# A change to a kernel

A Trainium2 kernel in Tile. Each change is traced through the code before it is run; then its result is given, and at the end why.

## The inputs

The reference program's inputs, by name, type and shape:

~~~text
x: float32 [4, 256, 256]
ctx_512: float32 [4, 64, 64]
g_xattn: float32 [4]
g_ffn: float32 [4]
L0_xattn_Wq: float32 [2048, 256]
L0_xattn_w_kc_q: float32 [16, 128, 192]
L0_xattn_w_kc_kv: float32 [16, 128, 64]
L0_xattn_W_qr: float32 [16, 192, 64]
L0_xattn_W_kr: float32 [16, 64, 64]
L0_xattn_Wo: float32 [256, 2048]
L0_ffn_gate_w: float32 [16, 256]
L0_ffn_gate_b: float32 [16]
L0_ffn_w1: float32 [16, 176, 256]
L0_ffn_b1: float32 [16, 176]
L0_ffn_w2: float32 [16, 256, 176]
L0_ffn_b2: float32 [16, 256]
L0_ffn_w3: float32 [16, 176, 256]
L0_ffn_b3: float32 [16, 176]
L0_ffn_ws1: float32 [352, 256]
L0_ffn_bs1: float32 [352]
L0_ffn_ws2: float32 [256, 352]
L0_ffn_bs2: float32 [256]
L0_ffn_ws3: float32 [352, 256]
L0_ffn_bs3: float32 [352]
L1_xattn_Wq: float32 [2048, 256]
L1_xattn_w_kc_q: float32 [16, 128, 192]
L1_xattn_w_kc_kv: float32 [16, 128, 64]
L1_xattn_W_qr: float32 [16, 192, 64]
L1_xattn_W_kr: float32 [16, 64, 64]
L1_xattn_Wo: float32 [256, 2048]
L1_ffn_w1: float32 [1024, 256]
L1_ffn_b1: float32 [1024]
L1_ffn_w2: float32 [256, 1024]
L1_ffn_b2: float32 [256]
L2_xattn_Wq: float32 [256, 256]
L2_xattn_Wkv_expand: float32 [512, 64]
L2_xattn_Wout: float32 [256, 256]
L2_ffn_weight: float32 [256, 256]
L2_ffn_bias: float32 [256]
L3_xattn_Wq: float32 [256, 256]
L3_xattn_Wkv_expand: float32 [512, 64]
L3_xattn_Wout: float32 [256, 256]
L3_ffn_gate_w: float32 [256, 8]
L3_ffn_w_gate_up: float32 [8, 256, 1024]
L3_ffn_w_down: float32 [8, 512, 256]
L3_ffn_shared_gate_up: float32 [256, 1024]
L3_ffn_shared_down: float32 [512, 256]
~~~

## The kernel

This version passes the check below. Parts that the changes do not touch are left out, as marked.

~~~python
from contextlib import ExitStack
from itertools import zip_longest
import numpy as np
import concourse.bass as bass
import concourse.tile as tile
from concourse import mybir
from concourse.masks import make_identity
from concourse._compat import with_exitstack
F32 = mybir.dt.float32
BF16 = mybir.dt.bfloat16
F16 = mybir.dt.float16
I32 = mybir.dt.int32
U32 = mybir.dt.uint32
AF = mybir.ActivationFunctionType
ALU = mybir.AluOpType
AX = mybir.AxisListType
P = 128
B, S, D = 4, 256, 256
T = B * S
NT = T // P
TH = 512
NG = T // TH
TPG = TH // P
L, DC = 64, 64
NH, DK, CQ, CQH, R = 16, 128, 192, 96, 64
NP = NH // 2
NQ = NH // 4
# ... lines 28 to 31 left out
ROUND = 12582912.0
# ... lines 33 to 38 left out
def _blocks(experts, keep):
    return (T * keep + experts * (P - 1)) // P
# ... lines 41 to 57 left out
def tile_flamingo(ctx: ExitStack, tc: tile.TileContext, a: dict, out: bass.AP):
    nc = tc.nc
    const = ctx.enter_context(tc.tile_pool(name="const", bufs=1))
    sb = ctx.enter_context(tc.tile_pool(name="sb", bufs=2))
    dram = ctx.enter_context(tc.tile_pool(name="dram", bufs=1, space=bass.MemoryType.DRAM))
    psum = ctx.enter_context(tc.tile_pool(name="psum", bufs=2, space=bass.MemoryType.PSUM))
    def ps_mm():
        return psum.tile([P, 512], F32, tag="mm", name="mm", bufs=4)
    def ps_wide():
        return psum.tile([P, 2, 512], F32, tag="wide", name="wide", bufs=2)
    def t4(shape, name, dtype=F32):
        return sb.tile(shape, dtype, tag="t4", name=name, bufs=6)
    def region(tag, cols, name):
        return sb.tile([P, cols], F32, tag=tag, name=name, bufs=1)
    class Carver:
        def __init__(self, *regions):
            self.left = list(regions)
        def __call__(self, shape, dtype=F32):
            n = int(np.prod(shape[1:]))
            words = n if dtype in (F32, I32) else (n + 1) // 2
            i = next(i for i, r in enumerate(self.left) if r.shape[1] >= words)
# ... lines 79 to 87 left out
    def small(shape, name, bufs=3, dtype=F32):
        return sb.tile(shape, dtype, tag=name, name=name, bufs=bufs)
# ... lines 90 to 105 left out
    ident = const.tile([P, P], F32, tag="ident", name="ident")
    make_identity(nc, ident)
    ones = const.tile([P, P], F32, tag="ones", name="ones")
# ... lines 109 to 128 left out
    block = take(NB0)
# ... lines 130 to 137 left out
    before = take(P, left16)
# ... lines 139 to 141 left out
    ident16 = const.tile([P, P], BF16, tag="ident16", name="ident16")
# ... lines 143 to 148 left out
    def whole(src, parts=P):
# ... lines 150 to 163 left out
    def head_attention(layer, quant):
        def pieces(w):
            made = whole(a[f"L{layer}_q_out"])(w)
# ... lines 167 to 187 left out
    at = [0, 0]
# ... lines 189 to 191 left out
            w = sb.tile([P, 2048], F32, tag="C", name=f"w_{name}", bufs=C_SLOTS)
# ... lines 193 to 197 left out
    def forward(n):
        for _ in range(min(n, len(waiting))):
            waiting.pop(0)[1]()
    def ready(name):
        while any(name == of for of, _ in waiting):
# ... lines 203 to 210 left out
        for name, parts, at, n in (("w13", P, 0, W0U), ("w2", R2, W0U, 2 * D)):
# ... lines 212 to 215 left out
    def load_experts3(lo, hi, after=None):
# ... lines 217 to 267 left out
        ps = ps_mm()
# ... lines 269 to 272 left out
        ps = ps_mm()
# ... lines 274 to 302 left out
    def tiled(rows, layer):
        order = "(p t) d -> p t d" if layer == 0 else "(t p) d -> p t d"
        return rows[:T].rearrange(order, t=NT)
# ... lines 306 to 308 left out
    def layernorm(g, scalar=False):
        mv = small([P, TPG, 2], "mv")
        for i in range(TPG):
            st = small([P, 6], "st")
            nc.vector.bn_stats(st, x[g * TPG + i])
            nc.vector.bn_aggr(mv[:, i, :], st)
        rstd = small([P, TPG], "rstd")
        nc.scalar.activation(rstd, mv[:, :, 1], AF.Sqrt, bias=eps)
        nc.vector.reciprocal(rstd, rstd)
        xn = []
        if scalar:
            shift = small([P, TPG], "shift")
            nc.vector.scalar_tensor_tensor(shift, mv[:, :, 0], -1.0, rstd, ALU.mult, ALU.mult)
        for i in range(TPG):
            n = sb.tile([P, D], F32, tag="xn", name="xn", bufs=6)
            if scalar:
                nc.scalar.activation(n, x[g * TPG + i], AF.Identity, bias=shift[:, i : i + 1], scale=rstd[:, i : i + 1])
                xn.append(n)
                continue
            kept["normal"] = nc.vector.tensor_scalar(
                n, x[g * TPG + i], mv[:, i, 0:1], rstd[:, i : i + 1], ALU.subtract, ALU.mult
            )
            xn.append(n)
        return xn
    def transposed(tiles, dtype=F32):
        xT = sb.tile([P, 2, TH], dtype, tag="xT", name="xT", bufs=2)
        for c in range(2):
            ps = ps_mm()
            for i, n in enumerate(tiles):
                nc.tensor.transpose(ps[:, i * P : (i + 1) * P], n[:, c * P : (c + 1) * P], ident)
            evacuate(xT[:, c, :], ps)
        return xT
    def normalised():
        out = []
        for g in range(NG):
            xn = layernorm(g)
            out.append((transposed(xn), xn))
        return out
    def mm2(ps, w, xT):
        for c in range(2):
            nc.tensor.matmul(ps, w(c), xT[:, c, :], start=(c == 0), stop=(c == 1))
    def exponentials(e, src):
        groups, n = e.shape[1], e.shape[2]
        mx = sb.tile([P, 16], F32, tag="mx", name="mx", bufs=3)[:, :groups]
        nc.vector.tensor_reduce(mx, src, AX.X, ALU.max)
        nc.vector.tensor_tensor(e, src, mx.unsqueeze(2).to_broadcast([P, groups, n]), ALU.subtract)
        nc.scalar.activation(e, e, AF.Exp)
    def weights(e):
        groups, n = e.shape[1], e.shape[2]
        sm = sb.tile([P, 16], F32, tag="sm", name="sm", bufs=3)[:, :groups]
        nc.vector.tensor_reduce(sm, e, AX.X, ALU.add)
        nc.vector.reciprocal(sm, sm)
        nc.gpsimd.tensor_tensor(e, e, sm.unsqueeze(2).to_broadcast([P, groups, n]), ALU.mult)
# ... lines 362 to 364 left out
    def transposed_pairs(e):
        aT = t4([P, NP, P], "attnT")
        ev = e.rearrange("p h l -> p (h l)")
        for half in range(2):
            ps = ps_mm()
            for i in range(4):
                pr = half * 4 + i
                nc.tensor.transpose(ps[:, i * P : (i + 1) * P], ev[:, pr * P : (pr + 1) * P], ident)
# ... lines 373 to 379 stand in the diff
            next(beside, None)
            if i < NT:
                made[i] = scores(i)
            if i >= 3:
                gated_add(i - 3, outs.pop(i - 3)[:, :D], gate)
            if 1 <= i <= NT:
                weights(made[i - 1])
            if 2 <= i < NT + 2:
                outs[i - 2] = attend(i - 2, made.pop(i - 2))
    def in_turn(n, first, second):
        pending = None
        for i in range(n):
            made = first(i)
            if pending is not None:
                second(i - 1, pending)
            pending = made
        second(n - 1, pending)
    def fold_scores0():
        wqk = region("wqk", 2048, "wqk0")
        wide = wqk[:, :1024].rearrange("p (f i s d) -> p f i s d", f=NQ, i=2, s=2)
# ... lines 400 to 402 left out
        for f2 in range(NQ // 2):
            wides = [ps_mm() for _ in range(2)]
            rests = [ps_mm() for _ in range(2)]
# ... lines 406 to 445 left out
    def fold_queries0(f):
        w = loaded[f"L0_qk{f}"]
        w_q = w[:, :1024].rearrange("k (h d) -> k h d", h=4)
        w_kc = w[:, 1024:1792].rearrange("k (h q) -> k h q", h=4)
        for c in range(2):
            for up in range(2):
                ps = ps_mm()
# ... lines 453 to 462 left out
                nc.scalar.copy(
# ... lines 464 to 471 left out
    def fold_output(w_kv, parts):
# ... lines 473 to 475 left out
        for part in parts:
            w_o, n, done = part()
# ... lines 478 to 508 left out
    def latent_attend(qcT, wvo, gate, swapped=False, beside=iter(())):
# ... lines 510 to 551 left out
    def attention0(gate):
        xT = [transposed(layernorm(0))]
# ... lines 554 to 600 left out
        def rest_to_latent(f):
            sums[f, 1] = [ps_mm() for _ in range(2)]
            qrs = [made.pop(6 * f + 2 + g) for g in range(NG)]
            for s in range(2):
                for g in range(NG):
# ... lines 606 to 617 left out
        def finished(f, g):
            for up, ps in enumerate(sums.pop((f, g))):
                last.append(nc.scalar.copy(qcT[g][:, 2 * f + up, :], ps))
        wide = None
        later = prepare()
        last: list = []
        output = fold_output(w_kv0, [lambda: (w_o0, NH, lambda: None)])
        for n in range(6 * NQ + 2):
            f, m = divmod(n, 6)
            if n == 2:
                xT.append(transposed(layernorm(1)))
            if f < NQ:
# ... lines 630 to 632 left out
                if m % 3 == 1 and f >= NQ - 2:
                    next(output)
# ... lines 635 to 642 left out
            if n >= 6:
                next(later, None)
        tanh = nc.scalar.activation(tg, gates, AF.Tanh)
        tc.add_manual_dep(
            tanh.ins,
            last[-1].ins.name,
            mybir.DependencyInfo(mybir.DependencyClass.NoSync, mybir.DependencyReason.SCHED_ONLY),
            reason="its table is that of the exponentials",
# ... lines 651 to 653 left out
        s2 = kept["s2"] = sb.tile([P, 768], F32, tag="hits", name="s2", bufs=1)
# ... lines 655 to 657 left out
            load_experts0(e, e + 4)
        latent_attend(qcT, wvo, gate, swapped=True)
        load_experts0(14, 16)
    def fold1():
        w_qr = ready("L1_qr")[:CQH].rearrange("q (s h r) -> q s h r", s=2, h=NH)
        inner = t4([P, NP, DK], "inner")
        for h8 in range(2):
            w_kcT = ready(f"L1_qk{h8}")[:CQH].rearrange("q (h s k) -> q h s k", h=NP, s=2)
            ps = ps_mm()
# ... lines 667 to 679 stand in the diff
        used("L1_qr")
        w_kr = ready("L1_kv")[:, NH * DC : NH * DC + NP * DC].rearrange("r (i d) -> r i d", i=NP)
        folded = t4([DK, NP, 2, DC], "folded")
        pss = [ps_mm() for _ in range(2)]
        for i in range(NP):
            for j, ps in enumerate(pss):
                rows = slice(j * R, (j + 1) * R)
                nc.tensor.matmul(
                    ps[:, i * DC : (i + 1) * DC], inner[rows, i, :], w_kr[rows, i, :], start=True, stop=True
                )
        for j, ps in enumerate(pss):
            evacuate(folded[:, :, j, :], ps.rearrange("k (i d) -> k i d", i=NP))
        folded = folded.rearrange("k i j d -> k (i j) d")
        yield
        weff = region("weff", 2048, "weff").rearrange("p (c n) -> p c n", c=2)
        for h8 in range(2):
            w_q = ready(f"L1_wq{h8}").rearrange("k (h d) -> k h d", h=NP)
            for c in range(2):
                ps = ps_mm()
# ... lines 699 to 704 left out
                        stop=True,
                    )
                evacuate(weff[:, c, h8 * 512 : (h8 + 1) * 512], ps)
                if c:
                    used(f"L1_wq{h8}")
                yield
        wvo = yield from fold_output(ready("L1_kv")[:, : NH * DC], streamed("L1_wo", 2048, NP))
        used("L1_kv")
        return weff, wvo
    def attention1(gate):
        weff, wvo = kept.pop("fold1")
        ternary = ternary1()
        qcT = latents()
        def queries(g):
            xn = layernorm(g)
            yield
            xT = transposed(xn)
            for pr in range(NP):
                ps = ps_mm()
                mm2(ps, lambda c: weff[:, c, pr * P : (pr + 1) * P], xT)
                evacuate(qcT[g][:, pr, :], ps)
                if pr % 4 == 3:
                    yield
        for _ in queries(0):
            pass
        latent_attend(qcT, wvo, gate, beside=zip_longest(queries(1), ternary))
        for _ in ternary:
            pass
    def keys_values(layer, kbd, vbd):
        kept[layer] = kbd, vbd = (
# ... lines 735 to 737 left out
        w_kv = loaded[f"L{layer}"][:DC, 1024:1536]
        nc.gpsimd.memset(vbd, 0.0)
        yield
        for half in range(2):
            ps = ps_mm()
            kT = ps[:, : B * L].rearrange("p (b l) -> p b l", b=B)
            nc.tensor.matmul(kT, w_kv[:, half * P : (half + 1) * P], ctxT[:, :, 0, :], start=True, stop=True)
            if layer == 3:
                for i in range(4):
                    nc.scalar.mul(kbd[:, half, :, i, :], kT, which[:, i : i + 1])
                yield
                continue
            for b in range(B):
                nc.vector.tensor_tensor(
                    kbd[:, half, b],
                    kT[:, b : b + 1, :].to_broadcast([P, 4, L]),
                    which.unsqueeze(2).to_broadcast([P, 4, L]),
                    ALU.mult,
                )
        for b in range(B):
            ps = ps_mm()
# ... lines 759 to 762 left out
            for j in range(2):
                rows = slice(j * L, (j + 1) * L)
                if layer == 3:
                    nc.scalar.copy(vbd[rows, b, :, j, :], psv[rows, :, j, :])
                else:
                    evacuate(vbd[rows, b, :, j, :], psv[rows, :, j, :])
            yield
    def attention23(layer, gate, beside):
        kbd, vbd = kept.pop(layer)
        w = loaded[f"L{layer}"]
# ... lines 773 to 775 left out
        def queries(g):
            xn = layernorm(g, layer == 3)
            yield
            xT = transposed(xn)
            yield
            pss = [ps_mm() for _ in range(2)]
            for half, ps in enumerate(pss):
                mm2(ps, lambda c: w_q[:, c, half * P : (half + 1) * P], xT)
            for half, ps in enumerate(pss):
                nc.scalar.mul(xT[:, half, :], ps, 0.25)
            qT.append(xT)
        for _ in queries(0):
            pass
        def scores(t):
            g, i = divmod(t, TPG)
# ... lines 791 to 840 left out
            cT = sb.tile([P, 2 * P], F32, tag="xn", name="ctxTok", bufs=6)
# ... lines 842 to 865 left out
        for _ in beside:
# ... lines 867 to 910 left out
    def placed(mask, n, keep, nb, stride, number, cut, keeping):
        repeated = t4([P, 1024], "repeated")
        places16 = repeated[:, :512].bitcast(F16).rearrange("p (q t) -> p q t", t=NT)
        blocks16 = repeated[:, 512:].bitcast(F16)[:, : nb * NT].rearrange("p (b t) -> p b t", t=NT)
        number16 = cut([P, NT], F16)
        nc.gpsimd.tensor_copy(places16, place.unsqueeze(2).to_broadcast([P, P, NT]))
        nc.gpsimd.tensor_copy(blocks16, block16[:, :nb].unsqueeze(2).to_broadcast([P, nb, NT]))
        nc.gpsimd.tensor_copy(number16, number)
        order = [cut([P, NT, 8 + n]) for _ in range(2)]
# ... lines 920 to 925 left out
        ps = ps_mm()
        pos_ps = ps[:, : (NT + 1) * n].rearrange("p (t e) -> p t e", e=n)
        nc.tensor.matmul(pos_ps, before, m16, start=True, stop=False)
        for j in range(1, NT + 1):
            nc.tensor.matmul(pos_ps[:, j:, :], ones16, m16[:, : NT + 1 - j, :], start=False, stop=(j == NT))
        step, at = 1, 0
        while step < n:
            a_, b_ = order[at], order[1 - at]
            nc.vector.tensor_tensor(b_[:, :, 8:], a_[:, :, 8:], a_[:, :, 8 - step : 8 - step + n], ALU.add)
            step, at = 2 * step, 1 - at
        rank = cut([P, NT, n])
        nc.vector.tensor_tensor(rank, order[at][:, :, 8:], mask, ALU.mult)
        yield
# ... lines 939 to 945 left out
        nc.vector.tensor_tensor(
            per[:, :, :8],
            pos[:, NT, :].unsqueeze(2).to_broadcast([P, n, 8]),
            full.unsqueeze(1).to_broadcast([P, n, 8]),
            ALU.is_gt,
        )
        nc.vector.tensor_reduce(nblocks, per[:, :, :8], AX.X, ALU.add)
        nc.vector.tensor_tensor(
            per, nblocks.unsqueeze(1).to_broadcast([P, n, n]), upto[:, :n, :n], ALU.mult
        )
        nc.vector.tensor_reduce(ends, per, AX.X, ALU.add)
        nc.vector.tensor_tensor(first, ends, nblocks, ALU.subtract)
        place_of = cut([P, NT, n])
        nc.vector.scalar_tensor_tensor(
            place_of, first.unsqueeze(1).to_broadcast([P, NT, n]), float(P), pos[:, :NT, :], ALU.mult, ALU.add
        )
        yield
        dest = cut([P, keep * NT])
        rank2, place2 = (v.rearrange("p t e -> p (t e)") for v in (rank, place_of))
        for k in range(keep):
            nc.vector.scalar_tensor_tensor(own[:, k, :], rank2, float(k + 1), place2, ALU.is_equal, ALU.mult)
        nc.vector.tensor_reduce(dest, own.rearrange("p k (t e) -> p (k t) e", e=n), AX.X, ALU.add)
# ... lines 968 to 971 left out
        nc.vector.tensor_scalar(blk, dest, (1.0 - P) / 2, 1.0 / P, ALU.add, ALU.mult)
        nc.vector.tensor_scalar(blk, blk, ROUND, None, ALU.add)
        nc.vector.tensor_scalar(each, blk, ROUND, None, ALU.subtract)
        nc.vector.scalar_tensor_tensor(
            off16.rearrange("p k t -> p (k t)"), each, -float(P), dest, ALU.mult, ALU.add
        )
        yield
        hit = [cut([P, P, NT], F16) for _ in range(2)]
        val = [cut([P, nb, NT], F16) for _ in range(2)]
        ps = ps_mm()
        src = ps[:, :nb]
        for k in range(keep):
# ... lines 984 to 990 stand in the diff
                    h[:, :, t],
                    v[:, :, t],
                    start=(k == 0 and t == 0),
                    stop=(k == keep - 1 and t == NT - 1),
                )
            yield
        none = cut([P, nb])
        scatter = keeping([P, nb], I32)
# ... lines 999 to 1005 stand in the diff
        used_blocks = keeping([1, 1], I32)
        nc.vector.tensor_copy(used_blocks, ends[0:1, n - 1 : n])
        over = nc.vector.tensor_tensor(
            passed,
            block[:, :nb].unsqueeze(2).to_broadcast([P, nb, n]),
            ends.unsqueeze(1).to_broadcast([P, nb, n]),
            ALU.is_ge,
        )
        behind(over, listed)
        nc.vector.tensor_reduce(expert, passed, AX.X, ALU.add)
        nc.vector.tensor_scalar(expert, expert, n - 1.0, None, ALU.min)
        nc.vector.tensor_scalar(offset, expert[0:1], float(stride), None, ALU.mult)
        return gather, scatter, expert, offset, used_blocks
    def stored(normal, layer, n):
        xd = dram.tile([T, D + n], F32, tag=f"xd{layer}", name=f"xd{layer}")
        for g, xn in enumerate(normal):
            for i, n in enumerate(xn):
                t = g * TPG + i
                nc.sync.dma_start(out=tiled(xd, layer)[:, t, :D], in_=n)
        return xd
    def with_weights(xd, layer, gated):
        nc.sync.dma_start(out=tiled(xd, layer)[:, :, D:], in_=gated)
    class Experts:
        def __init__(self, route, xd, n, nb, stride, width, chunk, sums, w, bias, hTs, between, rows, hot, room):
            self.gather, self.scatter, self.expert, self.offset, self.used = route
            self.xd, self.experts, self.nb, self.stride = xd, n, nb, stride
            self.width, self.chunk, self.n = width, chunk, width // chunk
            self.extra = 0 if bias is None else 1
            self.sums, self.w, self.bias, self.hTs = sums, w, bias, hTs
            self.between = between
            self.rows, self.hot, self.room = rows, hot, room
            self.held: list = []
            self.hits: dict = {}
            self.ring = [sb.tile([P, 4, D], F32, tag="xT", name="ring", bufs=2) for _ in range(2)]
            self.weight: dict = {}
            self.near: dict = {}
            self.xs: dict = {}
            self.at: dict = {}
            self.st: dict = {}
        def fetch(self, b):
            tag, bufs = ("xn", 6) if b < self.sure else ("low", 1)
            xs = sb.tile([P, 272 if b < self.sure else 512], F32, tag=tag, name="xs", bufs=bufs)[:, : D + self.experts]
            nc.gpsimd.indirect_dma_start(
                out=xs,
                out_offset=None,
                in_=self.xd,
                in_offset=bass.IndirectOffsetOnAxis(ap=self.gather[:, b : b + 1].bitcast(U32), axis=0),
            )
            self.xs[b] = xs
        def turn(self, b):
            st = t4([P, 1024], "blk")
            ps = ps_mm()
            for c in range(2):
                nc.tensor.transpose(ps[:, c * P : (c + 1) * P], self.xs[b][:, c * P : (c + 1) * P], ident)
            copied = nc.vector.tensor_copy(st[:, :D], ps[:, :D])
            if b < self.sure:
                for first in [b] * (b == 0) + [b + 4] * (b % 8 == 4):
                    n = min(8, self.sure - first)
                    if n > 0:
                        self.near[first // 8] = small([1, 8], "near", 2, I32)
                        behind(nc.vector.tensor_copy(self.near[first // 8][:, :n], self.offset[0:1, first : first + n]), copied)
            offset = self.near[b // 8][:, b % 8 : b % 8 + 1] if b < self.sure else self.offset[0:1, b : b + 1]
            n = self.experts
            own = small([P, E0], "own")
            at = D + self.width
            w = self.weight[b] = st[:, at : at + 1]
            nc.vector.scalar_tensor_tensor(
                own[:, :n],
                block[:, :n],
                self.expert[:, b : b + 1],
                self.xs.pop(b)[:, D:],
                ALU.is_equal,
                ALU.mult,
# ... lines 1079 to 1081 left out
            self.at[b] = nc.tensor.value_load(
                offset, min_val=0, max_val=self.stride * (self.w.shape[1] // self.stride - 1)
            )
        def up(self, b):
# ... lines 1086 to 1088 left out
            if self.bias is not None:
                nc.tensor.matmul(
                    ps[:, 0, : 2 * n], self.bias[1][:, b : b + 1].to_broadcast([96, P]), self.bias[0], start=True, stop=False
# ... lines 1092 to 1100 left out
                gate, lin = ps[:, 0, :n], ps[:, 0, n : 2 * n]
            else:
# ... lines 1103 to 1111 left out
                gate, lin = ps[:, 0, :n], ps[:, 1, :n]
            nc.scalar.activation(s, gate, AF.Silu)
            self.weighted = nc.vector.scalar_tensor_tensor(s, lin, self.weight.pop(b), s, ALU.mult, ALU.mult)
        def turn_hidden(self, b):
            st, f = self.st[b], self.chunk
            ps = ps_mm()
            k = f + self.extra
            for j in range(self.n):
                nc.tensor.transpose(ps[:k, j * P : (j + 1) * P], st[:, D + j * f : D + j * f + k], ident)
            hT = self.hTs(st, b)
            nc.scalar.copy(hT, ps[:k, : self.n * P])
            self.st[b] = st, hT
        def down(self, b):
            (st, hT), r = self.st.pop(b), self.at.pop(b) + 4 * self.width
            ps = ps_mm()
# ... lines 1127 to 1138 left out
            else:
                nc.scalar.copy(y, ps[:, :D])
            if b in self.hits:
                self.held.append((self.hits.pop(b), y))
                return
            nc.gpsimd.indirect_dma_start(
                out=self.sums[b % len(self.sums)],
                out_offset=bass.IndirectOffsetOnAxis(ap=self.scatter[:, b : b + 1].bitcast(U32), axis=0),
                in_=y,
                in_offset=None,
                compute_op=ALU.add,
            )
        def hit(self, b, room, after=None):
            base, step = self.rows
            row, at = small([P, 1], "row"), small([P, NT], "at")
            copied = nc.vector.tensor_copy(row, self.scatter[:, b : b + 1])
            if after is not None:
                behind(copied, after)
            nc.vector.tensor_scalar(at, base, row, -1.0 / step, ALU.subtract, ALU.mult)
            for h, first in room:
                n = h.shape[1]
                nc.vector.tensor_tensor(
                    h,
                    place.unsqueeze(1).to_broadcast([P, n, P]),
                    at[:, first : first + n].unsqueeze(2).to_broadcast([P, n, P]),
                    ALU.is_equal,
                )
            return room
        def add(self, held):
            for t in range(0, NT, 2):
                ps = ps_mm()
                for u in (t, t + 1):
                    for i, (hits, y) in enumerate(held):
                        h = next(h[:, u - v, :] for h, v in hits if v <= u < v + h.shape[1])
# ... lines 1173 to 1179 stand in the diff
                self.fetch(b)
            if not self.hot:
                self.blocks(0, sure, self.between, 4)
            used = nc.values_load(self.used, min_val=0, max_val=self.nb)
            with tc.If(used > sure):
                self.blocks(sure, self.nb, lambda i: None, 0)
# ... lines 1186 to 1193 stand in the diff
                    self.fetch(i + ahead)
                b = last - self.hot + (i - last // 2) // 5
                if last == self.sure and i >= last // 2 and i % 5 == last // 2 % 5 and b < last:
                    self.hits[b] = self.hit(b, self.room(b), self.weighted)
                if i < last:
                    self.turn(i)
                if i >= first + 2:
                    self.turn_hidden(i - 2)
                if first < i <= last:
# ... lines 1203 to 1205 left out
                between(i)
    def behind(later, sooner):
        tc.add_manual_dep(
            later.ins,
            sooner.ins.name,
            mybir.DependencyInfo(mybir.DependencyClass.NoSync, mybir.DependencyReason.DATA),
            reason="not sooner",
        )
    def in_three(n, first, second, third):
        for i in range(n + 2):
            for k, f in enumerate((first, second, third)):
                if 0 <= i - k < n:
                    f(i - k)
    def ffn0(gate):
        normal = normalised()
        xT = [xt for xt, _ in normal]
        xd = stored([xn for _, xn in normal], 0, E0)
# ... lines 1223 to 1225 left out
        def routing():
            gated, mask = yield from chosen(xT, gate0, E0, K0, gate0_b, gate, cut)
            with_weights(xd, 0, gated)
            route.append((yield from placed(mask, E0, K0, NB0, W0, number0, cut, places)))
        steps = routing()
        next(steps)
        s13 = big[:, S13 : S13 + 4 * HS].rearrange("p (k c n) -> p k c n", k=2, c=2)
        s2 = kept.pop("s2").rearrange("p (f o) -> p f o", f=len(HS0))
        held: dict = {}
        def up(g, f):
            at, n = HS0[f]
            ps = ps_wide()
            for k in range(2):
                mm2(ps[:n, k, :], lambda c: s13[:, k, c, at : at + n], xT[g])
            if f % 2 == 0:
                held[g, f // 2] = t4([P, 2, TH], "shared")
            h = held[g, f // 2][:, f % 2, :]
            nc.scalar.activation(h[:n], ps[:n, 0, :], AF.Silu, bias=shared_b[:n, 0, f : f + 1])
            nc.vector.scalar_tensor_tensor(h[:n], ps[:n, 1, :], shared_b[:n, 1, f : f + 1], h[:n], ALU.add, ALU.mult)
            if f == len(HS0) - 1:
                nc.gpsimd.memset(h[n : n + 1], 1.0)
        def down(t):
            g, i = divmod(t, TPG)
# ... lines 1249 to 1261 stand in the diff
        units = [(up, 0, f) for f in range(3)] + [(up, 1, 0)]
# ... lines 1263 to 1270 stand in the diff
        for _ in steps:
            pass
        placing = route[0]
        expert = placing[2]
        choice = places([96, NB0], BF16)
        nc.vector.tensor_scalar(choice, expert[:96], expert_of, None, ALU.is_equal)
        def hTs(st, b):
            return st[: FC0 + 1, 440:696]
# ... lines 1279 to 1286 stand in the diff
                    ended.append(end.value)
# ... lines 1288 to 1304 stand in the diff
            if i < 2:
                if not hits:
                    hits.append(region("wqk", 2048, "hits"))
                return [(hits[0][:, i * 1024 : (i + 1) * 1024].rearrange("p (t q) -> p t q", t=NT), 0)]
            most = sb.tile([P, 768], F32, tag="hits", name="hits", bufs=1)
            rest = sb.tile([P, 512], F32, tag="low", name="hits", bufs=1)[:, :D]
            return [(h.rearrange("p (t q) -> p t q", q=P), t) for h, t in ((most, 0), (rest, 6))]
        rows = block[:, :NT], float(NT)
        moe = Experts(
            placing, xd, E0, NB0, W0, F0, FC0, sums0, big[:, : E0 * W0], (bias_0, choice), hTs, between, rows, HOT0, room
        )
        moe.run(SURE0, collect)
        paced[0] = False
        forward(len(waiting))
        kept["fold1"] = ended[0]
        load_experts3(0, EARLY3, added[-1])
    def ffn3(gate):
        normal = normalised()
        xT = [xt for xt, _ in normal]
        xd = stored([xn for _, xn in normal], 3, E3)
        cut = Carver(*(region(tag, 2048, "scratch3") for tag in ("weff", "wqk")))
        route: list = []
        def routing():
            gated, mask = yield from chosen(xT, gate3, E3, K3, None, gate, cut)
            with_weights(xd, 3, gated)
            route.append((yield from placed(mask, E3, K3, NB3, W3, number3, cut, cut)))
        steps = routing()
        next(steps)
        gu = loaded["L3_sgu"].rearrange("p (c k n) -> p c k n", c=2, k=2)
        dn = loaded["L3_sd"][:, :1024].rearrange("p (f o) -> p f o", f=4)
        held: dict = {}
        def up(g, f):
            ps = ps_wide()
            for k in range(2):
                mm2(ps[:, k, :], lambda c: gu[:, c, k, f * P : (f + 1) * P], xT[g])
            if f % 2 == 0:
                held[g, f // 2] = t4([P, 2, TH], "shared")
            h = held[g, f // 2][:, f % 2, :]
            nc.scalar.activation(h, ps[:, 0, :], AF.Silu)
            nc.vector.tensor_tensor(h, ps[:, 1, :], h, ALU.mult)
        def down(t):
            g, i = divmod(t, TPG)
            ps = ps_mm()
            for f in range(4):
                nc.tensor.matmul(
                    ps[:, :D],
                    held[g, f // 2][:, f % 2, i * P : (i + 1) * P],
# ... lines 1352 to 1355 left out
            gated_add(t, ps[:, :D], gate)
        units = [(up, 0, f) for f in range(4)] + [(up, 1, 0)]
        for t in range(TPG):
            units += [(down, t)] + ([(up, 1, t + 1)] if t < 3 else [])
        units += [(down, t) for t in range(TPG, NT)]
        for unit, *of in units:
            unit(*of)
            next(steps, None)
        for _ in steps:
# ... lines 1365 to 1371 left out
        moe = Experts(route[0], xd, E3, NB3, W3, F3, P, sums3, big, None, hTs, lambda i: None, None, 0, None)
        moe.run(SURE3)
    def ternary(k):
        return loaded[f"L1_w{k}"][:, :1024].bitcast(BF16)
# ... lines 1376 to 1380 left out
    def ternary1():
        n = D * 1024
        sums = small([P, 2], "sums", 1)
        for k in range(2):
            part = small([P, 16], "part", 2)
            for i in range(4):
                done = nc.vector.tensor_reduce(
                    part[:, i * 4 : (i + 1) * 4],
                    loaded[f"L1_w{k + 1}"][:, i * 512 : (i + 1) * 512].rearrange("p (a b) -> p a b", a=4),
                    AX.X,
                    ALU.add,
                    apply_absolute_value=True,
                )
                behind(done, kept["normal"])
                yield
            nc.vector.tensor_reduce(sums[:, k : k + 1], part, AX.X, ALU.add)
        ps = ps_mm()
        nc.tensor.matmul(ps[:, :2], ones, sums, start=True, stop=True)
        thr = small([P, 2], "thr", 1)
        nthr = small([P, 2], "nthr", 1)
        nc.vector.tensor_scalar(thr, ps[:, :2], 1.0 / n, 0.7, ALU.mult, ALU.mult)
        nc.vector.tensor_scalar(nthr, thr, -1.0, None, ALU.mult)
        for k in range(2):
            for i in range(4):
                v = loaded[f"L1_w{k + 1}"][:, i * 512 : (i + 1) * 512]
                low = sb.tile([P, 512], F32, tag="low", name="low", bufs=1)
                nc.vector.tensor_scalar(low, v, nthr[:, k : k + 1], None, ALU.is_le)
                nc.vector.scalar_tensor_tensor(
                    ternary(k + 1)[:, i * 512 : (i + 1) * 512], v, thr[:, k : k + 1], low, ALU.is_ge, ALU.subtract
                )
                yield
    def ffn1(gate):
        b2_1 = output_bias("b2_1", a["L1_b2"].partition_broadcast(P))
        w1 = ternary(1).rearrange("p (c f) -> p c f", c=2)
        w2 = ternary(2).rearrange("p (f o) -> p f o", f=8)
        hidden = big[:, HIDDEN:].bitcast(BF16).rearrange("p (g k f t) -> p g k f t", g=NG, k=3, f=8)
        def inputs(g):
            two = sb.tile([P, 2, 2, TH], BF16, tag="xT", name="xT", bufs=2)
            more = t4([P, 1024], "more")
            third = more[:, :512].bitcast(BF16).rearrange("p (c t) -> p c t", c=2)
            xn = layernorm(g)
            for c in range(2):
                ps = ps_mm()
                for i, n in enumerate(xn):
                    nc.tensor.transpose(ps[:, i * P : (i + 1) * P], n[:, c * P : (c + 1) * P], ident)
                rest = more[:, 512:]
                nc.scalar.copy(two[:, 0, c, :], ps)
                nc.vector.tensor_tensor(rest, ps, two[:, 0, c, :], ALU.subtract)
                nc.scalar.copy(two[:, 1, c, :], rest)
                nc.vector.tensor_tensor(third[:, c, :], rest, two[:, 1, c, :], ALU.subtract)
            return two[:, 0], two[:, 1], third
        xT = [inputs(0)]
        def up(g):
            for f2 in range(4):
                if g == 0 and f2 == 1:
                    xT.append(inputs(1))
                h = t4([P, 2, TH], "h")
                for j in range(2):
                    f = 2 * f2 + j
                    ps = ps_mm()
                    for k, term in enumerate(xT[g]):
# ... lines 1442 to 1449 left out
                    nc.scalar.activation(h[:, j, :], ps, AF.Gelu, bias=b1_1[:, f : f + 1])
                three_terms([hidden[:, g, k, 2 * f2 : 2 * f2 + 2, :] for k in range(3)], h, h, f2 % 2 == 1)
            return hidden[:, g]
        def down(g, terms):
            for i in range(TPG):
                ps = ps_mm()
# ... lines 1456 to 1460 left out
                            w2[:, f, :],
                            start=(f == 0 and k == 0),
                            stop=(f == 7 and k == 2),
                        )
                y = sb.tile([P, D], F32, tag="xn", name="y", bufs=6)
                nc.vector.tensor_tensor(y, ps[:, :D], b2_1, ALU.add)
                gated_add(g * TPG + i, y, gate)
        in_turn(NG, up, down)
# ... lines 1469 to 1503 stand in the diff
        for i, n in enumerate(xn):
# ... lines 1505 to 1528 stand in the diff
        attention1,
        ffn1,
        lambda gate: keyed(2, gate),
        ffn2,
        lambda gate: keyed(3, gate),
        ffn3,
    ]
    for i, step in enumerate(steps):
        k = 4 * (i % 2) + i // 2
        if step is ffn1:
            kept["weights2"] = weights2(tg[:, 6:7])
        step(tg[:, k : k + 1])
    for i in range(4):
        rows = slice(i * T // 4, (i + 1) * T // 4)
        to, of = (v[rows].rearrange("(p r) d -> p (r d)", r=4) for v in (out, sums3[0]))
        engine = nc.scalar if i % 2 else nc.sync
        engine.dma_start(out=to, in_=of)
def _rope(length, dim):
    f32 = np.float32
    inv = f32(1.0) / np.power(f32(10000.0), np.arange(0, dim, 2, dtype=f32) / f32(dim))
    f = np.arange(length, dtype=f32)[:, None] * inv[None, :].astype(f32)
# ... lines 1550 to 1552 left out
def _layout(i):
    a = {
        "x": i["x"].reshape(T, D),
# ... lines 1556 to 1558 left out
    sin, cos = sin.T.reshape(2, CQH, S), cos.T.reshape(2, CQH, S)
# ... lines 1560 to 1565 left out
    for n in (0, 1):
# ... lines 1567 to 1577 left out
        wo = w["Wo"].T.reshape(NH, DK, D).transpose(1, 0, 2).reshape(DK, -1)
        if n == 0:
            a["L0_rk"], a["L0_kv"], a["L0_wo"] = rk, kv, wo
            wq = w["Wq"].reshape(NQ, 4, DK, D).transpose(0, 2, 1, 3).reshape(NQ, DK, -1)
            kc = w["w_kc_q"].reshape(NQ, 4, DK, CQ).transpose(0, 2, 1, 3).reshape(NQ, DK, -1)
            a["L0_qk"] = np.concatenate([wq, kc], axis=2)
# ... lines 1584 to 1598 left out
    a["L0_s13"] = np.concatenate([_halves(f[k].T) for k in ("ws1", "ws3")], axis=1)
# ... lines 1600 to 1662 left out
~~~

## The check

Each version is built for the chip and then run in the instruction-level simulator with its race detector on. The run must end, and the outputs must be finite and agree with the reference within bounds. A version can fail by a data race, a semaphore race, a deadlock, NaN or inf, wrong values, a read of memory that it has not written, or a refusal by the build. The simulator fills memory that was never written with NaN and refuses most reads of bytes that still belong to an earlier tile. Tile gives a tile its slot at its first write; tiles of one tag take their slots in the order in which the code first writes them, while other ready work may be reordered; a deadlock over slots is found when the kernel is built.

## Change 1, to the kernel above

~~~diff
--- before.py
+++ after.py
@@ -373,7 +373,7 @@
             nc.scalar.copy(aT[:, half * 4 : half * 4 + 4, :].rearrange("p i t -> p (i t)"), ps)
         return aT
     def gated_add(t, ps, gate):
-        nc.vector.scalar_tensor_tensor(x[t], ps, gate, x[t], ALU.mult, ALU.add)
+        return nc.vector.scalar_tensor_tensor(x[t], ps, gate, x[t], ALU.mult, ALU.add)
     def in_flight(scores, attend, gate, beside=iter(())):
         made, outs = {}, {}
         for i in range(NT + 3):
@@ -667,13 +667,14 @@
             for i in range(4):
                 for s in range(2):
                     for j in range(2):
-                        nc.tensor.matmul(
+                        made = nc.tensor.matmul(
                             ps[j * R : (j + 1) * R, i * DK : (i + 1) * DK],
                             w_qr[:, s, h8 * NP + 2 * i + j, :],
                             w_kcT[:, 2 * i + j, s, :],
                             start=(s == 0),
                             stop=(s == 1),
                         )
+                        behind(made, kept["shared"])
             evacuate(inner[:, h8 * 4 : h8 * 4 + 4, :].rearrange("r i k -> r (i k)"), ps)
             used(f"L1_qk{h8}")
             yield
@@ -984,7 +985,7 @@
             h, v = hit[k % 2], val[k % 2]
             nc.vector.tensor_tensor(h, places16, off16[:, k : k + 1, :].to_broadcast([P, P, NT]), ALU.is_equal)
             nc.vector.tensor_tensor(v, blocks16, blk16[:, k : k + 1, :].to_broadcast([P, nb, NT]), ALU.is_equal)
-            nc.vector.tensor_tensor(v, v, number16.unsqueeze(1).to_broadcast([P, nb, NT]), ALU.mult)
+            kept["ones"] = nc.vector.tensor_tensor(v, v, number16.unsqueeze(1).to_broadcast([P, nb, NT]), ALU.mult)
             for t in range(NT):
                 nc.tensor.matmul(
                     src,
@@ -999,7 +1000,7 @@
         gather = keeping([P, nb], I32)
         nc.vector.tensor_scalar(none, src, 0.0, spare, ALU.is_equal, ALU.mult)
         nc.vector.scalar_tensor_tensor(scatter, src, -1.0, none, ALU.add, ALU.add)
-        listed = nc.vector.tensor_scalar(gather, scatter, T - 1, None, ALU.bitwise_and)
+        listed = kept["listed"] = nc.vector.tensor_scalar(gather, scatter, T - 1, None, ALU.bitwise_and)
         passed = own.rearrange("p k m -> p (k m)").bitcast(F16)[:, : nb * n].rearrange("p (b e) -> p b e", e=n)
         expert = keeping([P, nb])
         offset = keeping([1, nb], I32)
@@ -1173,7 +1174,8 @@
                         at = (u - t) * D
                         nc.tensor.matmul(ps[:, at : at + D], h, y, start=(i == 0), stop=(i == len(held) - 1))
                 two = stream[:, t : t + 2, :]
-                nc.vector.tensor_tensor(two, ps.rearrange("p (u d) -> p u d", u=2), two, ALU.add)
+                done = nc.vector.tensor_tensor(two, ps.rearrange("p (u d) -> p u d", u=2), two, ALU.add)
+            return done
         def run(self, sure, collect=None):
             self.sure = sure
             for b in range(4):
@@ -1186,8 +1188,7 @@
             if self.hot:
                 self.blocks(0, sure, self.between, 4)
                 last = collect()
-                self.add(self.held)
-                last()
+                last(self.add(self.held))
         def blocks(self, first, last, between, ahead):
             for i in range(first, last + 2):
                 if i + ahead < last:
@@ -1249,13 +1250,16 @@
             ps = ps_mm()
             for f, (_, n) in enumerate(HS0):
                 n += f == len(HS0) - 1
-                nc.tensor.matmul(
+                kept["shared"] = nc.tensor.matmul(
                     ps[:, :D],
                     held[g, f // 2][:n, f % 2, i * P : (i + 1) * P],
                     s2[:n, f, :],
                     start=(f == 0),
                     stop=(f == len(HS0) - 1),
                 )
+            if t >= TPG:
+                behind(gated_add(t, ps[:, :D], gate), kept["listed" if t >= NT - 2 else "ones"])
+                return
             y = sb.tile([P, D], F32, tag="xn", name="y", bufs=6)
             nc.scalar.mul(y, ps[:, :D], gate)
             nc.gpsimd.tensor_tensor(x[t], x[t], y, ALU.add)
@@ -1263,8 +1267,10 @@
         for t in range(TPG):
             units += [(down, t)] + ([(up, 1, t + 1)] if t < 2 else [])
         units += [(down, t) for t in range(TPG, NT)]
-        for unit, *of in units:
+        for i, (unit, *of) in enumerate(units):
             unit(*of)
+            if i > 2:
+                next(steps, None)
             if unit is up and of == [1, 2]:
                 load_experts0(12, 14)
             next(steps, None)
@@ -1279,8 +1285,9 @@
         fold = fold1()
         ended = []
         paced[0] = True
+        next(fold)
         def between(i):
-            if (i == 0 or i > 4 and i % 4 == 1) and not ended:
+            if i % 5 == 4 and not ended:
                 try:
                     next(fold)
                 except StopIteration as end:
@@ -1288,17 +1295,20 @@
             forward(1)
         added, hits = [], []
         def collect():
+            kept["quantised"] = quantised(moe.weighted)
             more = []
             for g in range(NG):
                 for sums in sums0:
                     m = t4([P, TPG, D], "more")
                     nc.sync.dma_start(out=m, in_=tiled(sums, 0)[:, g * TPG : (g + 1) * TPG, :])
                     more.append(m)
-            def last():
+            def last(hot):
+                nc.gpsimd.tensor_tensor(more[2], more[2], more[3], ALU.add)
                 for t in range(0, NT, 2):
                     two, its = stream[:, t : t + 2, :], slice(t % TPG, t % TPG + 2)
-                    for m in more[t // TPG * 2 :][:2]:
+                    for m in more[: 2] if t < TPG else more[2:3]:
                         added.append(nc.vector.tensor_tensor(two, two, m[:, its, :], ALU.add))
+                        behind(added[-1], hot)
             return last
         def room(b):
             i = b - SURE0 + HOT0
@@ -1469,35 +1479,43 @@
         used("L1_w1")
         used("L1_w2")
         load_experts3(EARLY3, E3)
-    def weights2(gate):
+    def quantised(after):
         w = loaded["L2"][:, 1536:2048].rearrange("p (c d) -> p c d", c=2)
+        q16 = loaded["L2"][:, 1536:2048].bitcast(BF16).rearrange("p (c d q) -> p c d q", c=2, d=2)[:, :, :, :P]
         ws = small([P, 2], "ws", 1)
         inv = small([P, 2], "wsi", 1)
-        largest = nc.vector.tensor_reduce(ws, w, AX.X, ALU.max, apply_absolute_value=True)
-        behind(largest, kept["normal"])
+        behind(nc.vector.tensor_reduce(ws, w, AX.X, ALU.max, apply_absolute_value=True), after)
         nc.vector.tensor_scalar(ws, ws, 1e-8, 1.0 / 127.0, ALU.max, ALU.mult)
         nc.vector.reciprocal(inv, ws)
-        wq = t4([P, 2, D], "wq")
         for c in range(2):
-            q = wq[:, c, :]
-            nc.vector.tensor_scalar(q, w[:, c, :], inv[:, c : c + 1], ROUND, ALU.mult, ALU.add)
+            q = w[:, c, :]
+            nc.vector.tensor_scalar(q, q, inv[:, c : c + 1], ROUND, ALU.mult, ALU.add)
             nc.vector.tensor_scalar(q, q, ROUND, 127.0, ALU.subtract, ALU.min)
-            nc.vector.tensor_scalar(q, q, -128.0, ws[:, c : c + 1], ALU.max, ALU.mult)
-        nc.vector.tensor_scalar(wq, wq, gate, None, ALU.mult)
+            kept["whole"] = nc.vector.tensor_scalar(q16[:, c], q.rearrange("p (d q) -> p d q", d=2), -128.0, None, ALU.max)
+        return q16, ws
+    def weights2(gate):
+        q16, ws = kept.pop("quantised")
         kept_2 = sb.tile([P, 768], F32, tag="hits", name="kept_2", bufs=1)
-        wqT = kept_2[:, :512].rearrange("p (d o) -> p d o", d=2)
+        wqT = kept_2[:, :256].bitcast(BF16).rearrange("p (d o) -> p d o", d=2)
+        scale, bias = kept_2[:, 256:512], kept_2[:, 512:]
         ps = ps_mm()
+        flat = ps[:, :256].bitcast(BF16)
         for d in range(2):
             for c in range(2):
-                nc.tensor.transpose(
-                    ps[:, d * D + c * P : d * D + (c + 1) * P], wq[:, c, d * P : (d + 1) * P], ident
-                )
-        nc.scalar.copy(wqT.rearrange("p d o -> p (d o)"), ps)
-        bias_2 = kept_2[:1, 512:]
-        nc.sync.dma_start(out=bias_2, in_=a["L2_bias"].partition_broadcast(1))
-        nc.vector.tensor_scalar(bias_2, bias_2, gate[:1], None, ALU.mult)
-        return wqT, bias_2
+                nc.tensor.transpose(flat[:, d * D + c * P : d * D + (c + 1) * P], q16[:, c, d, :], ident16)
+        nc.scalar.copy(wqT.rearrange("p d o -> p (d o)"), flat)
+        nc.sync.dma_start(out=bias, in_=a["L2_bias"].partition_broadcast(P))
+        nc.gpsimd.tensor_scalar(bias, bias, gate, None, ALU.mult)
+        nc.vector.tensor_scalar(ws, ws, gate, None, ALU.mult)
+        spread = sb.tile([P, D], F32, tag="xn", name="spread", bufs=6)
+        for c in range(2):
+            nc.vector.tensor_scalar(spread[:, c * P : (c + 1) * P], ident, ws[:, c : c + 1], None, ALU.mult)
+        ps = ps_mm()
+        nc.tensor.matmul(ps[:, :D], ones, spread, start=True, stop=True)
+        nc.scalar.copy(scale, ps[:, :D])
+        return wqT, scale, bias
     def rounded(g):
+        bias = kept["weights2"][2]
         xn = layernorm(g, True)
         xs = small([P, TPG], "xs")
         xi = small([P, TPG], "xi")
@@ -1505,24 +1523,36 @@
             nc.vector.tensor_reduce(xs[:, i : i + 1], n, AX.X, ALU.max, apply_absolute_value=True)
         nc.vector.tensor_scalar(xs, xs, 1.0 / 127.0, 1e-12, ALU.mult, ALU.max)
         nc.vector.reciprocal(xi, xs)
+        whole_numbers = []
         for i, n in enumerate(xn):
             nc.vector.tensor_scalar(n, n, xi[:, i : i + 1], ROUND, ALU.mult, ALU.add)
-            nc.vector.tensor_scalar(n, n, ROUND, xs[:, i : i + 1], ALU.subtract, ALU.mult)
-        return xn
+            q = n.bitcast(BF16).rearrange("p (d q) -> p d q", d=2)[:, :, :P]
+            nc.vector.tensor_scalar(q, n.rearrange("p (d q) -> p d q", d=2), ROUND, None, ALU.subtract)
+            whole_numbers.append(q)
+        for i in range(TPG):
+            t = g * TPG + i
+            nc.gpsimd.tensor_tensor(x[t], x[t], bias, ALU.add)
+        return whole_numbers, xs
     def ffn2(gate):
         used("L2")
-        wqT, bias_2 = kept.pop("weights2")
-        for g in range(NG):
-            xqT = transposed(kept.pop("rounded") if g == 0 else rounded(g))
+        wqT, scale, _ = kept["weights2"]
+        for g, (xq, xs) in enumerate([kept.pop("rounded"), rounded(1)]):
+            xqT = sb.tile([P, 2, TH], BF16, tag="xT", name="xT", bufs=2)
+            for c in range(2):
+                ps = ps_mm()[:, : TH // 2].bitcast(BF16)
+                for i, q in enumerate(xq):
+                    nc.tensor.transpose(ps[:, i * P : (i + 1) * P], q[:, c, :], ident16)
+                nc.scalar.copy(xqT[:, c, :], ps)
             for i in range(TPG):
                 t = g * TPG + i
                 ps = ps_mm()
-                nc.tensor.matmul(ps[:, :D], ones[:1], bias_2, start=True, stop=False)
                 for d in range(2):
                     nc.tensor.matmul(
-                        ps[:, :D], xqT[:, d, i * P : (i + 1) * P], wqT[:, d, :], start=False, stop=(d == 1)
+                        ps[:, :D], xqT[:, d, i * P : (i + 1) * P], wqT[:, d, :], start=(d == 0), stop=(d == 1)
                     )
-                nc.vector.tensor_tensor(x[t], ps[:, :D], x[t], ALU.add)
+                y = sb.tile([P, D], F32, tag="xn", name="y", bufs=6)
+                nc.vector.scalar_tensor_tensor(y, ps[:, :D], xs[:, i : i + 1], scale, ALU.mult, ALU.mult)
+                nc.gpsimd.tensor_tensor(x[t], x[t], y, ALU.add)
     steps = [
         attention0,
         ffn0,
~~~

### Trace

1. The hunks in order.
- `gated_add` returns its instruction.
- `fold1`: each matmul into the "mm" tiles that fill `inner` gets a NoSync edge behind `kept["shared"]`.
- `placed`: names two Vector instructions, `kept["ones"]` and `kept["listed"]`.
- `Experts.add` returns its last add; `run` calls `last(self.add(self.held))`.
- ffn0 `down`: names each matmul `kept["shared"]`; tokens 4 to 7 use `gated_add` behind "ones" or "listed", and no longer take an "xn" tile.
- ffn0 unit loop: one more `next(steps, None)` from unit 3 on.
- `next(fold)` once before the experts; `between` fires at `i % 5 == 4`.
- `collect`: calls `quantised`; GpSimd sums `more[2] += more[3]`; the adds go behind `hot`.
- `quantised`: rounds `loaded["L2"][:, 1536:2048]` in place, writes a bf16 view `q16` over it; tags "ws", "wsi".
- `weights2`: bf16 transposes into PSUM, tag "hits" recut into `wqT`, `scale`, `bias`, a new "xn" tile `spread`.
- `rounded`, `ffn2`: bf16 views over "xn" tiles, bias added on GpSimd, new "xn" tile `y`, both groups rounded first.

2. Are "ones" and "listed" set before `down` reads them? Units: 0 to 2 `up(0,f)`, 3 `up(1,0)`, 4 `down0`, 5 `up(1,1)`, 6 `down1`, 7 `up(1,2)`, 8 `down2`, 9 `down3`, 10 to 13 `down4` to `down7`. Resumes before unit 10: 1 + 3 + 2·7 = 18; before unit 12: 22. `placed` yields three times in the printed lines, then sets "ones" in the first `k` trip, and "listed" after `keep` more yields. The yields of `chosen` and K0 are left out, so the count cannot be completed. No earlier call of `placed` exists, so a shortfall would be a KeyError at build; no printed line shows one.

3. Do the new edges close a cycle? Every edge points to an instruction traced earlier, so a cycle needs a slot. `ps_mm` has 4 slots. `down4` to `down7` hold their "mm" tile until `gated_add`, which waits on routing Vector work. "ones" reads SBUF only and depends on `pos_ps`, first written long before. "listed" depends on `src`, first written at the matmul right after the first "ones", hence before `down4` is traced. By write order `src` has its slot before any delayed tile asks for one. While `down6` and `down7` both hold theirs, `src`, these two and at most one more are live, which fits in four.

4. `fold1` edges. `kept["shared"]` is the last matmul of `down7` when `next(fold)` runs. The edge only delays `fold1`. `inner` takes one of six "t4" slots; the `held` tiles are released by the `down` matmuls, which precede it.

5. Does `fold` finish? It yields 2 + 1 + 4 times plus those of `fold_output`, and `kept["fold1"] = ended[0]` needs the end. `between` sees `i` up to `SURE0 + 1`. Old resumes: 1 plus i = 5, 9, 13, ...; new: 1 plus i = 4, 9, 14, ... For a last `i` of 25 that is 7 against 6; for 41, 11 against 9. SURE0 and the yields of `fold_output` are left out, so an empty `ended` is possible but not shown.

6. `collect`. `more` holds g0·s0, g0·s1, g1·s0, g1·s1, since the old slice `[t // TPG * 2 :][:2]` took two per group. New: t = 0, 2 add `more[0]`, `more[1]`; t = 4, 6 add `more[2]`, which already holds `more[3]`. The sums are equal. The GpSimd add has SBUF operands only, and its DMA inputs are tracked tiles. `quantised(moe.weighted)` refers to the last `up` of `blocks(0, sure, ...)`, traced outside the `If`, because the hot path runs that call after it. Whether `loaded["L2"]` is loaded by then is in lines left out; `forward(len(waiting))` comes later, so this stays open.

7. In-place bf16 write in `quantised`. The view has 1024 bf16 per partition, split c=2, d=2, q=256, cut to `:P`. For c = 0, d = 0 the output is bytes 0 to 255 and the input is fp32 bytes 0 to 511; d = 1 writes 512 to 767 and reads 512 to 1023. Element k is written at byte 2k and read at byte 4k from the same base, so a write lands only on elements already read. The Trainium skill, VectorE: DVE Perf Modes, warns that two-port mode splits the pattern at the outermost dimension and breaks partial overlaps. Here the split is at d, and each half overlaps only itself, so either mode gives the same bytes. The instruction reads and writes one tile on one engine, and Tile orders it after the two earlier in-place steps.

8. The same in `rounded`: `n` is 256 fp32, 512 bf16, d=2, q=256, cut to 128. Bases are bytes 0 and 512 for both input and output, so step 7 applies. Values are whole numbers within ±127, and weights within −128 to 127, all exact in bf16. Products summed over 256 terms stay below 2^23, exact in fp32.

9. PSUM legality. `flat` is 512 bf16, 1 KiB, inside one bank. The Trainium skill, PSUM — Partial Sum Buffer, states that transposes write the input dtype uncast and that even-length, unit-step runs starting on 4 bytes land at their own addresses. Offsets 0, 128, 256, 384 elements meet that. The reader is `nc.scalar.copy`, and ScalarE reads any dtype. All 512 elements are written before the copy. The following groups begin with `start=(d == 0)` or `start=True`, so stale bits are cleared. `scalar_tensor_tensor(y, ps, xs, scale, ...)` has one PSUM tensor input.

10. Values. `flat[:, d*D + c*P + p]` gives `wqT[k, d, o]` with o = c·128 + p, as before. `spread[p, c*P + j] = ident[p, j]·ws[p, c]`; the `ones` matmul sums over p, giving `scale[m, c*P + j] = ws[j, c]·gate` on every row. `y = ps · xs[token] · scale[o]`, and tokens sit on partitions in both `ps` and `xs`. `kept_2` regions 0:256, 256:512, 512:768 are disjoint and each written. Bias is added after `layernorm(g, True)` is traced, so Tile orders the write after those reads of `x`. `kept["weights2"]` is set before `ffn1`, earlier than `keyed(2, ...)`; the call site of `rounded(0)` is left out.

11. Slot count on "xn", six slots. `kept["rounded"]` holds 4 tiles; `rounded(1)` is now traced before any transpose and wants 4 more. Tiles 5 and 6 fit; 7 and 8 wait for group 0 tiles. Those are released by the group 0 transposes, which need only `xq`, "mm" slots and an "xT" slot, none depending on group 1. Then `y0` is ninth and needs a slot while group 1 holds four: two are free once group 0 is released. Each `y` is freed by its GpSimd add, which follows the bias add on `x[t]`; for t = 0 to 3 that was traced in `rounded(0)`. Group 1 transposes follow and free the rest. Since ready work may be reordered, no cycle forms. "xs" has 3 slots and two are live; "xT" has two tiles in two slots.

12. `used("L2")` stays in `ffn2`, after `weights2` has read `q16`. `spread` is freed by its matmul at once.

13. Weighing. No printed line produces a fault. The open items are generator counts (steps 2 and 5, a build error) and the load time of "L2" (step 6), all resting on lines left out. The riskiest new access is the in-place bf16 write of `q16`, closed by the view `[:, :, :, :P]` with q = 256, which aligns each output half with its input half. The forecast is a pass, with a build refusal or a slot deadlock on "xn" as the next likeliest outcomes.

Verdict before the run: it passes the check (chance of passing: 66 in 100).

### Result

The version deadlocked.

~~~text
DeadlockException: Deadlock detected!
Tile xs_2064 (needed by I-2067, InstDMACopy from kernel.py::1049) is waiting for a slot of tag 'xn' of pool 'sb' (bufs=6); all of that tag's slots are held by xs_1687, xs_1691, xs_1695, xs_1699, xs_2014, xs_2037.
Tile blk_1722 (needed by I-1717, BassTileConditionalBlock from kernel.py::1186) is waiting for a slot of tag 't4' of pool 'sb' (bufs=6); only 1 of that tag's slots is held (by inner_1665), but this control-flow block can't start until as many are free as its body uses.
Tile w_L1_wq0_2197 (needed by I-2198, InstDMACopy from kernel.py::148) is waiting for a slot of tag 'C' of pool 'sb' (bufs=3); all of that tag's slots are held by w_L1_kv_480, w_L1_qk1_1684, w_L1_qr_304.
If the tiles on a line above must be live at the same time, raise bufs= for their tag or give some of them another tag.
  line 1689, in kernel: with tile.TileContext(nc) as tc:
~~~

## Trying a fix

The conditional block (`with tc.If(used > sure)`) wants all six "t4" slots free, since only `inner_1665` holds one. The new `next(fold)` before `moe.run` writes `inner` before that block. Its last readers, the matmuls into `folded`, are traced at the third resume, inside the `blocks` call after the `If`; their "mm" tiles come after those of the body. The block waits for `inner`, and `inner` for work behind the block. The "xn" line follows: four prefetched `xs` tiles and two later ones wait behind it. The "C" line follows too: weights wait for later fold steps. A repair can start the fold after the block. `between(0)` does so with the same number of resumes; finishing `folded` early would only leave that "t4" tile live instead.

~~~diff
--- before.py
+++ after.py
@@ -1286,7 +1286,6 @@
         ended = []
         paced[0] = True
-        next(fold)
         def between(i):
-            if i % 5 == 4 and not ended:
+            if (i == 0 or i % 5 == 4) and not ended:
                 try:
                     next(fold)
~~~

No fold tile is live across the `If`, as in the passing kernel, while the new pace and the edges behind `kept["shared"]` stay. The resume count is unchanged, and the build got past `ended[0]`, so the fold still ends. The remaining risk is a second fault that the deadlock hid: the "xn" order in `ffn2`, the in-place bf16 views, or the new adds. Groups of eight "xn" tiles already pass in `normalised`, so a pass is more likely. Chance of passing: 79 in 100.

The patched version read memory that it had not written, or went out of bounds.

~~~text
RuntimeError: Attempt to read data for sbuf tensor w_L2_4174 (id: 404) accessed memory that's potentially conflicting with
  - w_L1_wo1_3211 (line 192, id: 321)
~~~

### A second try, on top of the first

The first fault is gone: the build completes, and a fault that the deadlock hid shows. A read of `w_L2_4174` meets bytes that still belong to `w_L1_wo1_3211`, an earlier tile of a "C" slot. Step 6 left the load time open. `collect` calls `quantised` while `paced[0]` is still true; `forward(len(waiting))` comes only after `moe.run`. `loaded["L2"]` raised no KeyError, so the tile was already entered, while its copies likely still stood in `waiting`. Then the reduce is traced before the copy that fills columns 1536 to 2048, and nothing makes it wait. The line that set this off is the unguarded lookup in `quantised`. A repair must trace the load first; `ready("L2")` does that where the rounding starts, as `fold1` does for its weights. `q16` reads the same tile.

~~~diff
--- before.py
+++ after.py
@@ -1480,5 +1480,5 @@
         load_experts3(EARLY3, E3)
     def quantised(after):
-        w = loaded["L2"][:, 1536:2048].rearrange("p (c d) -> p c d", c=2)
+        w = ready("L2")[:, 1536:2048].rearrange("p (c d) -> p c d", c=2)
         q16 = loaded["L2"][:, 1536:2048].bitcast(BF16).rearrange("p (c d q) -> p c d q", c=2, d=2)[:, :, :, :P]
         ws = small([P, 2], "ws", 1)
~~~

The `ready` call forwards the waiting loads until none named "L2" is left, so the copy is traced before the reduce and Tile orders the two. Its slot comes from `L1_wo1`, whose readers in the finished fold are traced earlier, so no new wait cycle should form. The risk is that the queue is not what delays this load, or that a fault in `weights2`, `rounded` or `ffn2` was hidden. A pass is still more likely. Chance of passing: 80 in 100.

The patched version passed the check.

The pass bears out both repairs, though the patched version was not run on a chip. That copies of "L2" still stood in `waiting` was a guess at left-out lines; the pass fits it. The patch cures the deadlock and the early read for the check. It gives up the first resume of `fold` ahead of the conditional block; the other hunks stay. The queue might also be emptied before `quantised` is called. No hunk is proven alone.

## Why change 1 failed

The rule that decides the first fault is in the message: this control-flow block can't start until as many "t4" slots are free as its body uses. Before the change, `fold` was first resumed at `i == 0` in `between`, after the `If`, so `inner` never spanned it.

The second rule: Tile orders a read behind a load only if the load is traced first. The old `weights2` ran after `forward(len(waiting))`; `quantised` runs before it.

On a chip. The build stops while the instructions are being ordered, so no program exists and nothing reaches a chip.

The trace in hindsight. Step 4 stopped short: "`inner` takes one of six "t4" slots; the `held` tiles are released by the `down` matmuls, which precede it." That sentence holds, but the step checked that `inner` gets a slot and not how long it keeps it.

The printed code shows `next(fold)` above `moe.run`, the `yield` with half of `inner` written, and `with tc.If(used > sure):` ahead of `self.blocks(0, sure, self.between, 4)`. Step 6 noted that order and applied it only to `moe.weighted`. Step 5 treated the moved resume only as a count; its 7 against 6 and 11 against 9 are right. The number of blocks in the body is left out, but the crossing deserved an open suspicion.

Step 6 rightly left the load time of "L2" open, and the second run met that fault. The printed `paced[0] = True` and the later `forward(len(waiting))` were reason to weigh it more heavily than step 13 did, which listed it as open but named only a build refusal and a slot deadlock on "xn" as the next likeliest outcomes.

Step 13's "No printed line produces a fault" is false. The "xn" deadlock that it ranked next was that of `ffn2` in step 11; the "xn" line of the message names the `xs` tiles of `fetch` instead, and the patched version passed with the order of `ffn2` unchanged.

To carry over. When a change moves a generator's resume, or any first write of a pool tile, ahead of a `tc.If`, list the tiles first written before the block and last read after it. Compare the slots left in each such tag with what the body takes from that tag. When a read of a queued weight moves earlier, check that its load is traced before it.
